# A change to a kernel

A Trainium2 kernel in raw Bass. Each change is traced through the code before it is run; then its result is given, and at the end why.

## The inputs

From the reference program:

~~~python
kernel_name = 'mk_decoder_postln_d1_seqx_r4_8e2ea2'
~~~

The reference program's inputs, by name, type and shape:

~~~text
x: float32 [32, 256, 256]
ctx_1024: float32 [32, 77, 256]
L0_attn_w_qkv: float32 [256, 768]
L0_attn_b_qkv: float32 [768]
L0_attn_w_proj: float32 [256, 256]
L0_attn_b_proj: float32 [256]
L0_xattn_w_q: float32 [256, 1024]
L0_xattn_w_k: float32 [256, 1024]
L0_xattn_w_v: float32 [256, 1024]
L0_xattn_w_o: float32 [1024, 256]
L0_ffn_k0: bool [512, 1024]
L0_ffn_k1: bool [1024, 1024]
L0_ffn_k2: bool [1024, 256]
L0_ffn_s0: float32 []
L0_ffn_s1: float32 []
L0_ffn_s2: float32 []
~~~

## The kernel

This version passes the check below. Parts that the changes do not touch are left out, as marked.

~~~python
from contextlib import ExitStack
import concourse.bass as bass
from concourse import mybir
F32 = mybir.dt.float32
F32R = mybir.dt.float32r
F16 = mybir.dt.float16
BF16 = mybir.dt.bfloat16
U8 = mybir.dt.uint8
ALU = mybir.AluOpType
ACT = mybir.ActivationFunctionType
AX_X = mybir.AxisListType.X
P = 128
# ... lines 13 to 17 left out
def decoder_layer(nc, x, ctx, w_qkv, b_qkv, w_proj, b_proj, w_q, w_k, w_v, w_o, k0, k1, k2, s0, s1, s2, out):
    B, S, D = x.shape
    SK = ctx.shape[1]
    H = 16
    HD = D // H
    XD = w_q.shape[1] // H
    F = k1.shape[0]
    KD = D // P
    TB = S // P
    NP = H // 2
    KX = w_q.shape[1] // P
    KF = F // P
    R1_SCALE = 1.0 / 16
    CT = 112
    GROUPS = (4, 4, 4, 4, 3, 3)
    TILE0 = tuple(sum(GROUPS[:n]) for n in range(len(GROUPS)))
    NG = len(GROUPS)
    N_CONST = 11
# ... lines 36 to 43 left out
    with ExitStack() as stack:
        def sb(name, shape, dt):
            return stack.enter_context(nc.sbuf_tensor(name, shape, dt))
        def sem(name):
            return stack.enter_context(nc.semaphore(name))
        wqkv_h = sb("wqkv_h", [P, KD, 3 * D], F32R)
        wqkv_l = sb("wqkv_l", [P, KD, 3 * D], F32R)
# ... lines 51 to 57 left out
        bias_qk = sb("bias_qk", [P, 2 * KD], F32)
        bias_v = sb("bias_v", [P, D], F32)
        bias_p = sb("bias_p", [P, TB, D], F32)
# ... lines 61 to 63 left out
        scal = sb("scal", [P, 3], F32)
# ... lines 65 to 76 left out
        q_st = sb("q_st", [P, NP, S], F32R)
        k_bd = sb("k_bd", [P, NP, 2, S], F32R)
        v = sb("v", [P, TB, H, 2 * HD], F32)
        k2_bd = sb("k2_bd", [P, KX, 2 * SK], F32)
        with ExitStack() as first:
            def sb1(name, shape, dt):
                return first.enter_context(nc.sbuf_tensor(name, shape, dt))
            stage = sb1("stage", [P, KD * H * XD], F32)
            c_in = [sb1(f"c_in{n}", [CT, 4, D], F32) for n in range(2)]
            with ExitStack() as loaded:
                wk, wv, wo = (loaded.enter_context(nc.sbuf_tensor(name, [P, KD * H * XD], F32)) for name in ("wk", "wv", "wo"))
                wk, wv = (w[:].rearrange("p (k n) -> p k n", k=KD) for w in (wk, wv))
                wo = wo[:].rearrange("p (k n) -> p k n", k=KX)
# ... lines 90 to 101 left out
        x_in = sb("x_in", [P, TB, D], F32)
        xb = sb("xb", [P, TB, D], F32)
        xt_h = sb("xt_h", [P, KD, S], F32R)
        xt_l = sb("xt_l", [P, KD, S], F32R)
# ... lines 106 to 108 left out
        qk_h = p2t[:, 0, 0:2 * KD, :]
        qk_l = p2t[:, 0, 2 * KD:4 * KD, :]
# ... lines 111 to 135 left out
        ps = stack.enter_context(nc.psum_tensor("ps", [P, 8, 512], F32))
        w_in = [[sem(f"w_in{n}_{c}") for c in range(2)] for n in range(3)] + [sem(f"w_in{n}") for n in (3, 4)]
        kb_in = [sem(f"kb_in{n}") for n in range(2)]
        small_in = sem("small_in")
        c_loaded = [sem(f"c_loaded{n}") for n in range(2)]
        k_saved = [sem(f"k_saved{n}") for n in range(4)]
        vo_saved = [[sem(f"vo_saved{n}_{c}") for c in range(2)] for n in range(2)]
        zero_saved = sem("zero_saved")
        x_loaded = sem("x_loaded")
        k2_loaded = sem("k2_loaded")
        vo_loaded = sem("vo_loaded")
        q_stacked = sem("q_stacked")
        k_stacked = sem("k_stacked")
# ... lines 149 to 152 left out
        const_pool = sem("const_pool")
        w_high = [sem(f"w_high{n}") for n in range(5)]
        w_low = [sem(f"w_low{n}") for n in range(5)]
        w_bin = sem("w_bin")
        coef = sem("coef")
        pe_ct, pe_k2, pe_v2, pe_vp = (sem("pe_" + n) for n in "ct k2 v2 vp".split())
        a_ct, a_k2, a_v2, a_vp = (sem("a_" + n) for n in "ct k2 v2 vp".split())
        d_ct, d_v2, d_vp = (sem("d_" + n) for n in "ct v2 vp".split())
        pe_xt, pe_qk, pe_v, pe_x2t = (sem("pe_" + n) for n in "xt qk v x2t".split())
# ... lines 162 to 164 left out
        a_xt, a_qk, a_x2t, a_nm, a_p, a_o, a_oh = (sem("a_" + n) for n in "xt qk x2t nm p o oh".split())
        a_x1t, a_q2, a_e2, a_p2t, a_vo, a_r0, a_r1, a_y3 = (
            sem("a_" + n) for n in "x1t q2 e2 p2t vo r0 r1 y3".split())
        d_xt, d_qk, d_v, d_x2t, d_mx, d_rc, d_on, d_ol, d_y1, d_x1, d_x1t = (
# ... lines 169 to 183 left out
        zero_d = nc.dram_tensor("zero_scratch", [2, NP, S], F32, kind="Internal").ap()
        block = stack.enter_context(nc.Block())
        stage_q = stage[:].rearrange("p (k n) -> p k n", k=KD)
        stage_qkv = stage[:, 0:KD * 3 * D].rearrange("p (k n) -> p k n", k=KD)
        stage_p = stage[:, KD * 3 * D:].rearrange("p (k n) -> p k n", k=KD)
        kb0 = stage[:, 0:KD * F // 2].bitcast(U8).rearrange("p (k n) -> p k n", k=2 * KD)
        kb2 = stage[:, KD * F // 2:KD * F // 2 + KF * D // 4].bitcast(U8).rearrange("p (k n) -> p k n", k=KF)
        kb1 = stage[:].bitcast(U8).rearrange("p (k n) -> p k n", k=KF)
        def qkv_pieces(dst):
            pieces = [(stage_qkv[:, :, 2 * D:], dst[:, :, 2 * D:])]
            for kk in range(KD):
                for m in range(2 * KD):
                    src = stage_qkv[:, kk, (m // 2) * D:(m // 2 + 1) * D].rearrange("p (n e d) -> p e d n", e=2, d=HD)
                    pieces.append((src[:, m % 2], dst[:, kk, m * P:(m + 1) * P].rearrange("p (d n) -> p d n", n=NP)))
            return pieces
        def first_part(w, c):
            if w.shape[1] == KX:
                return w[:, 0:2, :] if c == 0 else w[:, 2:, :]
            return w[:, :, 0:2 * P] if c == 0 else w[:, :, 2 * P:]
        CONTEXT_WEIGHTS = ((wv, wv_h, wv_l), (wk, wk_h, wk_l), (wo, wo_h, wo_l))
# ... lines 204 to 217 left out
        VO_CHUNKS = ((P, 0, VT - 1), (LAST_ROWS, VT - 1, VT + 1), (P, VT + 1, 2 * VT))
        P2T_UNITS = ((0, 1), (2, 3), (4,))
        @block.sync
        def _(sp):
            def load_ctx(g):
                if g >= 2:
                    sp.wait_ge(pe_ct, g - 1)
                n = GROUPS[g]
                rows = ctx_rows[TILE0[g] * CT:(TILE0[g] + n) * CT, :]
                sp.dma_start(c_in[g % 2][:, 0:n, :], rows.rearrange("(a p) d -> p a d", p=CT))\
                  .then_inc(c_loaded[g % 2], 16)
            def save_keys(g, j):
                k = KX * g + j
                n = GROUPS[g] * CT
                sp.wait_ge(a_k2, k + 1)
                sp.dma_start(k2_d[j, :, TILE0[g] * CT:TILE0[g] * CT + n], k_out[k % 4][:, 0:n])\
                  .then_inc(k_saved[k % 4], 16)
            def save_value_outputs(g, j):
                k = KX * g + j
                for c, ready in enumerate((a_vp, d_vp)):
                    tiles = min(2, GROUPS[g] - 2 * c)
                    row = (TILE0[g] + 2 * c) * CT
                    sp.wait_ge(ready, k + 1)
# ... lines 241 to 296 stand in the diff
                    sp.dma_start(k2_bd[64 * e:64 * e + 64, :, e * SK:(e + 1) * SK],
                                 k2_d[:, 64 * e:64 * e + 64, rows].rearrange("m p t -> p m t")).then_inc(k2_loaded, 16)
            def load_value_outputs(i):
                for g in range(2):
# ... lines 301 to 306 left out
            def load(j):
                sp.wait_ge(pe_xt, nth(j, 1, 0))
                sp.wait_ge(g_xb, nth(j, 1, 0))
                sp.dma_start(x_in[:], x_rows[bass.ds(j * S, S), :].rearrange("(b p) d -> p b d", p=P))\
                  .then_inc(x_loaded, 16)
            def query_stacks(j):
                if not (isinstance(j, int) and j == 0):
                    sp.wait_ge(pe_st, nth(j, NP, 0))
                sp.wait_ge(a_qk, nth(j, 4, 2))
                sp.dma_start(q_st[ROW_M:64 + ROW_M + 1:64, :, :].bitcast(F32), zero_d).then_inc(q_stacked, 16)
                for e in range(2):
                    for r in (64 * e, 64 * e + HD):
                        sp.dma_start(q_st[r:r + HD, :, :].bitcast(F32), qk_h[:, e, :].bitcast(F32)).then_inc(q_stacked, 16)
                sp.wait_ge(d_qk, nth(j, 4, 2))
                for e in range(2):
                    r = 64 * e + 2 * HD
                    sp.dma_start(q_st[r:r + HD, :, :].bitcast(F32), qk_l[:, e, :].bitcast(F32)).then_inc(q_stacked, 16)
            def key_stacks(j):
                sp.wait_ge(a_qk, nth(j, 4, 4))
                for e in range(2):
                    for r in (64 * e, 64 * e + 2 * HD):
                        sp.dma_start(k_bd[r:r + HD, :, e, :].bitcast(F32), qk_h[:, KD + e, :].bitcast(F32)).then_inc(k_stacked, 16)
                sp.wait_ge(d_qk, nth(j, 4, 4))
                for e in range(2):
                    r = 64 * e + HD
                    sp.dma_start(k_bd[r:r + HD, :, e, :].bitcast(F32), qk_l[:, KD + e, :].bitcast(F32)).then_inc(k_stacked, 16)
            def stack_max(j, half):
                sp.wait_ge(a_nm, nth(j, 2, half + 1))
                sp.wait_ge(q_stacked, nth(j, 112, 112))
                for e in range(2):
                    sp.dma_start(q_st[64 * e + ROW_M:64 * e + ROW_M + 1, 4 * half:4 * half + 4, :].bitcast(F32),
                                 neg_max[e::2, half, :].bitcast(F32)).then_inc(max_stacked[half], 16)
# ... lines 339 to 345 stand in the diff
                    sp.wait_ge(pe_o2, nth(i, 1, 0))
                load_value_outputs(i)
                stack_max(i, 1)
                if more:
                    query_stacks(i + 1)
                    key_stacks(i + 1)
                if g is not None:
                    store(g)
                if more:
                    stack_max(i + 1, 0)
            def store(f):
# ... lines 357 to 365 stand in the diff
                attention(i, i - 2)
            attention(B - 1, B - 3, more=False)
            store(B - 2)
            store(B - 1)
            sp.wait_ge(stored, 16 * B)
        @block.gpsimd
        def _(pool):
            pool.memset(ident[:], 0.0).then_inc(const_pool, 1)
            pool.wait_ge(const_pool, 1)
            pool.affine_select(out=ident[:], in_=ident[:], compare_op=ALU.not_equal, fill=1.0, base=0,
                               pattern=[[-1, P]], channel_multiplier=1).then_inc(const_pool, 1)
            pool.memset(q_st[:].bitcast(F32), 0.0).then_inc(const_pool, 1)
            pool.memset(k_bd[:].bitcast(F32), 0.0).then_inc(const_pool, 1)
            pool.memset(k2_bd[:], 0.0).then_inc(const_pool, 1)
            pool.memset(causal[:], 0.0).then_inc(const_pool, 1)
            pool.memset(minus_half[:], -0.5).then_inc(const_pool, 1)
            pool.memset(v[:], 1.0).then_inc(const_pool, 1)
            pool.wait_ge(const_pool, 8)
            pool.affine_select(out=causal[:, P:], in_=causal[:, P:], compare_op=ALU.is_ge, fill=MASKED, base=0,
                               pattern=[[-1, P]], channel_multiplier=1).then_inc(const_pool, 1)
            pool.wait_ge(const_pool, 9)
            for e in range(2):
                pool.memset(k_bd[64 * e + 32:64 * e + 64, :, e, :].bitcast(F32), 1.0).then_inc(const_pool, 1)
                pool.wait_ge(const_pool, 10 + e)
            pool.wait_ge(small_in, 16 * 10)
            def biased(j):
                pool.wait_ge(x_loaded, nth(j, 16, 16))
                pool.tensor_tensor(xb[:], x_in[:], bias_p[:], ALU.add).then_inc(g_xb, 1)
            def attention(i, f, g, more=True):
                for n in range(NP):
                    pool.wait_ge(a_p, nth(i, NP, n + 1))
# ... lines 397 to 404 left out
                for n, (rows, n0, n1) in enumerate(VO_CHUNKS):
                    pool.wait_ge(a_vo, nth(i, 3, n + 1))
                    pool.tensor_tensor(vo_l[0:rows, n0:n1, :], vo[0:rows, n0:n1, :],
                                       vo_h[0:rows, n0:n1, :].bitcast(F32), ALU.subtract).then_inc(g_vo, 1)
# ... lines 409 to 432 left out
        def _(act):
            def context_weights_high(n, c):
                act.wait_ge(w_in[n][c], 16)
                w, w_h, _ = CONTEXT_WEIGHTS[n]
                act.activation(first_part(w_h, c), first_part(w, c), ACT.Copy).then_inc(w_high[n], 1)
            def split_high(job):
                act.wait_ge(w_in[job], 48 if job == 3 else 16)
                for src, dst in split_pieces(job, 0):
                    last = act.activation(dst, src, ACT.Copy, scale=SPLIT_SCALE[job])
                last.then_inc(w_high[job], 1)
            def ctx_high(g):
# ... lines 444 to 448 left out
                act.activation(ct_h[g % 2][:, :, 0:n], ps[:, 0:KD, 0:n], ACT.Copy).then_inc(a_ct, 1)
            def keys_out(g, j):
# ... lines 451 to 453 left out
                if k >= 4:
                    act.wait_ge(k_saved[k % 4], 16 * (k // 4))
                act.activation(k_out[k % 4][:, 0:n], ps[:, 2, 0:n], ACT.Copy).then_inc(a_k2, 1)
            def values_high(g, j):
# ... lines 458 to 462 left out
                act.activation(v2t_h[k % 2][:, 0:n], ps[:, 3, 0:n], ACT.Copy).then_inc(a_v2, 1)
            def value_outputs_out(g, j):
                k = KX * g + j
                act.wait_ge(pe_vp, 2 * k + 1)
                if k >= 2:
                    act.wait_ge(vo_saved[k % 2][0], 16 * (k // 2))
                act.activation(vo_out[k % 2][:, 0:2, :].rearrange("p a (e d) -> p e a d", e=2),
                               ps[0:CT, 4:6, :].rearrange("p e (a d) -> p e a d", a=2), ACT.Copy).then_inc(a_vp, 1)
# ... lines 471 to 487 stand in the diff
                if not first_f:
                    act.wait_ge(stored, nth(f, 16, 0))
                act.activation(y3[:], x2[:], ACT.Copy).then_inc(a_y3, 1)
            def cross_queries(i, u):
                act.wait_ge(pe_q2, nth(i, 4, u + 1))
                act.activation(q2[:, 2 * u:2 * u + 2, :], ps[:, 6 + u % 2, :], ACT.Copy).then_inc(a_q2, 1)
# ... lines 494 to 501 left out
            def cross_probs(i, g, c):
                act.wait_ge(pe_p2t, nth(i, 6, 3 * g + c + 1))
                tiles = P2T_UNITS[c]
                rows, n0 = tile_rows(tiles[0]), tile_at(g, tiles[0])
                act.activation(p2t_h[0:rows, n0:n0 + len(tiles), :], ps[0:rows, p2t_bank(g, c), 0:len(tiles) * S],
                               ACT.Copy).then_inc(a_p2t, 1)
            def value_outputs_high(i, n):
                if n == 0:
                    act.wait_ge(vo_loaded, nth(i, 64, 64))
                rows, n0, n1 = VO_CHUNKS[n]
                act.activation(vo_h[0:rows, n0:n1, :], vo[0:rows, n0:n1, :], ACT.Copy).then_inc(a_vo, 1)
            def self_probs(i, n):
                act.wait_ge(pe_st, nth(i, NP, n + 1))
# ... lines 515 to 518 left out
            def self_output(i, m):
                act.wait_ge(pe_pv, nth(i, 4, 2 * m + 2))
                act.activation(o_raw[:, 2 * m:2 * m + 2, :], ps[:, 2, :], ACT.Copy).then_inc(a_o, 1)
# ... lines 522 to 524 left out
            def self_output_high(i, m):
                act.wait_ge(d_on, nth(i, 2, m + 1))
                act.activation(o_h[:, m, :], o_c[:, m, :], ACT.Copy).then_inc(a_oh, 1)
            def attention(i, first, f, first_f=False, more=True):
# ... lines 529 to 578 left out
                if not first:
# ... lines 580 to 582 left out
                if not first:
                    relu(0, r1_h, pe_z1, a_r1, f, 2)
                cross_probs(i, 1, 2)
                if more:
                    negated_max(i + 1, 0)
                if not first:
                    relu(1, r1_h, pe_z1, a_r1, f, 3)
            def transposed_x2(f):
                act.wait_ge(pe_x2t, nth(f, 1, 1))
                act.activation(x2t_h[:], ps[:, 0, :], ACT.Copy).then_inc(a_x2t, 1)
# ... lines 593 to 596 left out
            for g in range(NG):
                for j in range(KX):
                    values_high(g, j)
                    if j:
                        value_outputs_out(g, j - 1)
                    elif g:
                        value_outputs_out(g - 1, KX - 1)
# ... lines 604 to 609 stand in the diff
                        context_weights_high(2, 1)
# ... lines 611 to 621 stand in the diff
                attention(i, False, i - 1)
            attention(B - 1, False, B - 2, more=False)
            transposed_x2(B - 1)
            for u in range(4):
                relu(u % 2, r0_h, pe_z0, a_r0, B - 1, u)
# ... lines 627 to 630 left out
        def _(dve):
            def context_weights_low(n, c):
                dve.wait_ge(w_high[n], c + 1)
                w, w_h, w_l = CONTEXT_WEIGHTS[n]
                dve.tensor_tensor(first_part(w_l, c), first_part(w, c), first_part(w_h, c).bitcast(F32),
                                  ALU.subtract).then_inc(w_low[n], 1)
            def split_low(job):
                dve.wait_ge(w_high[job], 1)
                for (src, dst), (_, top) in zip(split_pieces(job, 1), split_pieces(job, 0)):
                    if SPLIT_SCALE[job] == 1.0:
                        last = dve.tensor_tensor(dst, src, top.bitcast(F32), ALU.subtract)
                    else:
                        last = dve.scalar_tensor_tensor(dst, src, SPLIT_SCALE[job], top.bitcast(F32),
                                                        ALU.mult, ALU.subtract)
                last.then_inc(w_low[job], 1)
            def ctx_low(g):
                n = GROUPS[g] * CT
                dve.wait_ge(a_ct, g + 1)
# ... lines 649 to 651 left out
                dve.tensor_tensor(ct_l[g % 2][:, :, 0:n], ps[:, 0:KD, 0:n], ct_h[g % 2][:, :, 0:n].bitcast(F32),
                                  ALU.subtract).then_inc(d_ct, 1)
# ... lines 654 to 661 left out
            def value_outputs_out(g, j):
# ... lines 663 to 665 left out
                if k >= 2:
                    dve.wait_ge(vo_saved[k % 2][1], 16 * (k // 2))
                dve.tensor_copy(vo_out[k % 2][:, 2:2 + tiles, :].rearrange("p a (e d) -> p e a d", e=2),
                                ps[0:CT, 6:8, 0:tiles * D].rearrange("p e (a d) -> p e a d", a=tiles)).then_inc(d_vp, 1)
            def layer_norm_stats(n, y, i):
                if n == 2:
                    dve.wait_ge(d_y3, nth(i, 2, 2))
                for b in range(TB):
                    dve.bn_stats(stats[:, n, b, :], y[:, b, :]).then_inc(d_bn[n], 1)
                for b in range(TB):
# ... lines 676 to 678 left out
            def layer_norm_apply(n, dst, y, done, i):
                dve.wait_ge(g_rs[n], nth(i, 1, 1))
                for b in range(TB):
                    dve.tensor_scalar(dst[:, b, :], y[:, b, :], mv[:, n, b, 0:1], rstd[:, n, b:b + 1],
                                      ALU.subtract, ALU.mult).then_inc(done, 1)
            def relu_low(bank, r_h, r_l, high_done, done, f, u):
# ... lines 685 to 691 stand in the diff
                    for b in range(TB):
                        k = 2 * h + b
                        width = (b + 1) * P
                        if not (isinstance(i, int) and i == 0 and k < 4):
# ... lines 696 to 717 stand in the diff
                dve.wait_ge(s_packed[m], nth(i, 16, 16))
                dve.reciprocal(s_c[:, m, :], s_c[:, m, :]).then_inc(d_rc, 1)
                dve.wait_ge(o_packed[m], nth(i, 16, 16))
                dve.wait_ge(d_rc, nth(i, 2, m + 1))
# ... lines 722 to 735 left out
            def cross_probs_low(i, g, c):
                dve.wait_ge(a_p2t, nth(i, 6, 3 * g + c + 1))
                tiles = P2T_UNITS[c]
                rows, n0 = tile_rows(tiles[0]), tile_at(g, tiles[0])
                dve.tensor_tensor(p2t_l[0:rows, n0:n0 + len(tiles), :].rearrange("p a b -> p (a b)"),
                                  ps[0:rows, p2t_bank(g, c), 0:len(tiles) * S],
                                  p2t_h[0:rows, n0:n0 + len(tiles), :].rearrange("p a b -> p (a b)").bitcast(F32),
                                  ALU.subtract).then_inc(d_p2t, 1)
            def attention(i, first, f, g, more=True):
                if not first:
# ... lines 746 to 841 left out
            def coefficients():
                dve.wait_ge(small_in, 16 * 10)
                dve.tensor_scalar(tmp2[:], scal[:, 0:2], 0.0, None, ALU.is_lt).then_inc(coef, 1)
                dve.wait_ge(coef, 1)
                dve.scalar_tensor_tensor(sgn[:], scal[:, 0:2], 0.0, tmp2[:], ALU.is_gt, ALU.subtract).then_inc(coef, 1)
# ... lines 847 to 850 left out
                dve.tensor_tensor(tmp2[:], scal[:, 0:2], sgn[:], ALU.mult).then_inc(coef, 1)
                dve.wait_ge(coef, 6)
                dve.scalar_tensor_tensor(ffn_coef[:, 3:4], tmp2[:, 0:1], tmp2[:, 1:2], scal[:, 2:3],
# ... lines 854 to 857 left out
            def binary_weights(n):
                dve.wait_ge(kb_in[n], 16 * (2 - n))
                if n == 0:
                    dve.tensor_tensor(w0[:], kb0[:, 0:KD, :], kb0[:, KD:2 * KD, :], ALU.subtract).then_inc(w_bin, 1)
                    dve.tensor_scalar(w2[:], kb2, 2.0, -1.0, ALU.mult, ALU.add).then_inc(w_bin, 1)
                else:
                    for c in range(2):
                        dve.tensor_scalar(w1[:, c * KF // 2:(c + 1) * KF // 2, :], kb1[:, c * KF // 2:(c + 1) * KF // 2, :],
                                          ffn_coef[:, 1:2], ffn_coef[:, 2:3], ALU.mult, ALU.add).then_inc(w_bin, 1)
                    dve.wait_ge(w_bin, 4)
                    dve.tensor_scalar(w0[:], w0[:], ffn_coef[:, 0:1], None, ALU.mult).then_inc(w_bin, 1)
# ... lines 869 to 872 left out
            for g in range(NG):
                for j in range(KX):
                    values_low(g, j)
                    if j:
                        value_outputs_out(g, j - 1)
                    elif g:
# ... lines 879 to 884 stand in the diff
                        context_weights_low(2, 1)
                if g == 0:
                    coefficients()
                if g < 2:
                    split_low(g + 3)
# ... lines 890 to 902 stand in the diff
                attention(i, False, i - 1, i - 2)
            attention(B - 1, False, B - 2, B - 3, more=False)
            ffn_sum(B - 2, 0)
            transposed_x2(B - 1)
# ... lines 907 to 918 left out
        def _(pe):
            pe.wait_ge(const_pool, 2)
            def ctx_transposes(g):
                pe.wait_ge(c_loaded[g % 2], 16 * (g // 2 + 1))
                if g >= 1:
                    pe.wait_ge(a_ct, g)
                    pe.wait_ge(d_ct, g)
# ... lines 926 to 930 left out
            def context_keys(g, m):
                k = KX * g + m
                n = GROUPS[g] * CT
                if g == 0:
                    pe.wait_ge(w_low[1], 1 if m < 2 else 2)
                if k >= 1:
                    pe.wait_ge(a_k2, k)
# ... lines 938 to 954 left out
            def value_outputs(g, m):
# ... lines 956 to 959 left out
                for c, read in enumerate((a_vp, d_vp)):
                    if k >= 1:
                        pe.wait_ge(read, k)
                    for a in range(2 * c, min(2 * c + 2, GROUPS[g])):
                        for n, (v2t, w) in enumerate(((v2t_h, wo_h), (v2t_h, wo_l), (v2t_l, wo_h))):
                            for e in range(2):
                                half = slice(64 * e, 64 * e + 64)
# ... lines 967 to 970 left out
            def transposes(src, bank, i, done):
                for kk in range(KD):
                    for b in range(TB):
                        last = pe.transpose(ps[:, bank, kk * S + b * P:kk * S + (b + 1) * P],
                                            src[:, b, kk * P:(kk + 1) * P], ident[:])
                last.then_inc(done, 1)
            def weights_by_tokens(dst, w_h, w_l, cols, a_h, a_l, low_ready=None):
                for n, (w, a) in enumerate(((w_h, a_h), (w_l, a_h), (w_h, a_l))):
                    if n == 2 and low_ready:
                        pe.wait_ge(*low_ready)
                    for kk in range(KD):
                        last = pe.matmul(dst, w[:, kk, cols], a[:, kk, :], start=kk == 0 and n == 0,
                                         stop=kk == KD - 1 and n == 2)
                return last
            def tokens_by_weights(dst, a_h, a_l, b, w_h, w_l, cols):
                rows = slice(b * P, (b + 1) * P)
                for n, (a, w) in enumerate(((a_h, w_h), (a_h, w_l), (a_l, w_h))):
                    for kk in range(KD):
                        last = pe.matmul(dst, a[:, kk, rows], w[:, kk, cols], start=kk == 0 and n == 0,
                                         stop=kk == KD - 1 and n == 2)
                return last
            def layer0(f, m):
# ... lines 993 to 998 left out
                for half, x2t in enumerate((x2t_h, x2t_l)):
                    for kk in range(KD):
                        last = pe.matmul(ps[:, u % 2, (m % 2) * S:(m % 2 + 1) * S], w0[:, kk, m * P:(m + 1) * P],
                                         x2t[:, kk, :], start=half == 0 and kk == 0, stop=half == 1 and kk == KD - 1)
                if m % 2:
                    last.then_inc(pe_z0, 1)
            def layer1(f, q):
# ... lines 1006 to 1013 left out
                for kk in (2 * part, 2 * part + 1):
                    dst = ps[:, u % 2, (m % 2) * S:(m % 2 + 1) * S]
                    pe.matmul(dst, w1[:, kk, m * P:(m + 1) * P], r0_h[:, kk, :], start=kk == 0, stop=False)
                    last = pe.matmul(dst, w1[:, kk, m * P:(m + 1) * P], r0_l[:, kk, :], start=False, stop=kk == KF - 1)
                if q % 8 == 7:
                    last.then_inc(pe_z1, 1)
            def layer2(f, b, blocks=range(KF)):
                if b == 0 and blocks[0] == 0:
                    pe.wait_ge(d_r1, nth(f, 4, 4))
                rows = slice(b * P, (b + 1) * P)
                for kk in blocks:
                    pe.matmul(ps[:, b, 0:D], r1_h[:, kk, rows], w2[:, kk, :], start=kk == 0, stop=False)
                    last = pe.matmul(ps[:, b, 0:D], r1_l[:, kk, rows], w2[:, kk, :], start=False, stop=kk == KF - 1)
                if kk == KF - 1:
                    last.then_inc(pe_z2, 1)
# ... lines 1029 to 1039 stand in the diff
                    pe.wait_ge(max_stacked[n // 4], nth(i, 32, 32))
                if n >= 2:
                    pe.wait_ge(a_p, nth(i, NP, n - 1))
                for e in range(2):
                    for kb in (1, 0):
                        last = pe.matmul(ps[:, 4 + 2 * (n % 2) + e, (1 - kb) * S:(2 - kb) * S],
                                         k_bd[:, n, e, kb * P:(kb + 1) * P], q_st[:, n, :], start=True, stop=True)
                last.then_inc(pe_st, 1)
            def values(i, g):
                pe.wait_ge(g_p, nth(i, NP, 2 * g + 2))
                if g == 0:
                    pe.wait_ge(a_nm, nth(i, 2, 2))
                if g == 2:
                    pe.wait_ge(a_o, nth(i, 2, 1))
                c = (g % 2) * S
                for b in range(TB):
                    for j in range(4):
                        src = pr[:, (2 * g + j // 2) % 4, j % 2, (1 - b) * P:(3 - 2 * b) * P]
# ... lines 1058 to 1086 stand in the diff
            def cross_queries(i, u):
                if u >= 2:
                    pe.wait_ge(a_q2, nth(i, 4, u - 1))
                for t in (2 * u, 2 * u + 1):
                    last = weights_by_tokens(ps[:, 6 + u % 2, (t % 2) * S:(t % 2 + 1) * S], wq_h, wq_l,
                                             slice(t * P, (t + 1) * P), xt_h, xt_l,
                                             (d_x1t, nth(i, 1, 1)) if t == 0 else None)
                last.then_inc(pe_q2, 1)
            def cross_scores(i, t):
# ... lines 1096 to 1099 left out
                for b in range(TB):
# ... lines 1101 to 1103 left out
            def cross_transposes(i, g, c):
# ... lines 1105 to 1110 left out
                for n in P2T_UNITS[c]:
                    rows = tile_rows(n)
                    for b in range(TB):
                        probs_in = p2[:, b, g].rearrange("p t h -> p (t h)")[:, n * P:n * P + rows]
                        last = pe.transpose(ps[0:rows, p2t_bank(g, c), (n % 2) * S + b * P:(n % 2) * S + (b + 1) * P],
                                            probs_in, ident[:])
                last.then_inc(pe_p2t, 1)
            def cross_output(i, g, c):
# ... lines 1119 to 1124 left out
                for n in P2T_UNITS[c]:
                    rows, at = tile_rows(n), tile_at(g, n)
# ... lines 1127 to 1246 left out
            for g in range(NG):
                pe.wait_ge(a_ct, g + 1)
                pe.wait_ge(d_ct, g + 1)
                for j in range(KX):
                    context_values(g, j)
                    if j:
                        value_outputs(g, j - 1)
                    elif g:
                        value_outputs(g - 1, KX - 1)
# ... lines 1256 to 1274 stand in the diff
            attention(1, 0, None)
            with pe.Fori(2, B - 1) as i:
                attention(i, i - 1, i - 2)
            attention(B - 1, B - 2, B - 3, more=False)
            for b in range(TB):
# ... lines 1280 to 1286 left out
            for b in range(TB):
# ... lines 1288 to 1302 left out
    shape = tuple(inputs["x"].shape)
# ... lines 1304 to 1307 left out
~~~

## The check

Each version is built for the chip and then run in the instruction-level simulator with its race detector on. The run must end, and the outputs must be finite and agree with the reference within bounds. A version can fail by a data race, a semaphore race, a deadlock, NaN or inf, wrong values, a read of memory that it has not written, or a refusal by the build. The simulator fills memory that was never written with NaN and refuses most reads of bytes that still belong to an earlier tile.

## Change 1, to the kernel above

~~~diff
--- before.py
+++ after.py
@@ -241,56 +241,6 @@
                     sp.dma_start(vo_d[j // 4, row:row + tiles * CT, (j % 4) * 512:(j % 4 + 1) * 512]
                                  .rearrange("(a p) f -> p a f", p=CT), vo_out[k % 2][:, 2 * c:2 * c + tiles, :])\
                       .then_inc(vo_saved[k % 2][c], 16)
-            load_ctx(0)
-            for c in range(2):
-                for n, w in enumerate((w_v, w_k)):
-                    sp.dma_start(first_part(CONTEXT_WEIGHTS[n][0], c),
-                                 first_part(w.rearrange("(k p) n -> p k n", p=P), c)).then_inc(w_in[n][c], 16)
-                rows = slice(0, 2 * P) if c == 0 else slice(2 * P, KX * P)
-                sp.dma_start(first_part(wo, c), w_o[rows, :].rearrange("(k p) n -> p k n", p=P))\
-                  .then_inc(w_in[2][c], 16)
-            load_ctx(1)
-            sp.dma_start(stage_qkv, w_qkv.rearrange("(k p) n -> p k n", p=P)).then_inc(w_in[3], 16)
-            for e in range(2):
-                sp.dma_start(stage_p[e::2], w_proj.rearrange("(k e p) n -> e p k n", e=2, p=64)[e]).then_inc(w_in[3], 16)
-            for m in range(2 * KD):
-                src = b_qkv[(m // 2) * D:(m // 2 + 1) * D].rearrange("(p e d) -> e d p", e=2, d=HD)[m % 2]
-                sp.dma_start(bias_qk[:, m:m + 1], src, allow_slow_non_contiguous=True).then_inc(small_in, 16)
-            sp.dma_start(bias_v[:], b_qkv[2 * D:3 * D].partition_broadcast(P)).then_inc(small_in, 16)
-            for b in range(TB):
-                sp.dma_start(bias_p[:, b, :], b_proj.partition_broadcast(P)).then_inc(small_in, 16)
-            for n, s in enumerate((s0, s1, s2)):
-                sp.dma_start(scal[:, n:n + 1], s.partition_broadcast(P)).then_inc(small_in, 16)
-            sp.wait_ge(const_pool, N_CONST)
-            sp.dma_start(zero_d, q_st[0:2, :, :].bitcast(F32)).then_inc(zero_saved, 16)
-            for g in range(NG):
-                for j in range(KX):
-                    if j:
-                        save_value_outputs(g, j - 1)
-                    elif g:
-                        save_value_outputs(g - 1, KX - 1)
-                    save_keys(g, j)
-                if g + 2 < NG:
-                    load_ctx(g + 2)
-                if g == 0:
-                    sp.wait_ge(w_low[3], 1)
-                    sp.dma_start(stage_q, w_q.rearrange("(k p) n -> p k n", p=P)).then_inc(w_in[4], 16)
-                if g == 1:
-                    sp.wait_ge(w_low[4], 1)
-                    sp.dma_start(kb0, k0.rearrange("(k p) n -> p k n", p=P)).then_inc(kb_in[0], 16)
-                    sp.dma_start(kb2, k2.rearrange("(k p) n -> p k n", p=P)).then_inc(kb_in[0], 16)
-                if g == 2:
-                    sp.wait_ge(w_bin, 2)
-                    sp.dma_start(kb1, k1.rearrange("(k p) n -> p k n", p=P)).then_inc(kb_in[1], 16)
-            save_value_outputs(NG - 1, KX - 1)
-            for n in range(4):
-                sp.wait_ge(k_saved[n], 16 * (KX * NG // 4))
-            for n in range(2):
-                for c in range(2):
-                    sp.wait_ge(vo_saved[n][c], 16 * (KX * NG // 2))
-            sp.wait_ge(w_bin, 4)
-            sp.wait_ge(zero_saved, 16)
-            sp.dma_start(x_in[:], x[0].rearrange("(b p) d -> p b d", p=P)).then_inc(x_loaded, 16)
             def load_keys(i):
                 rows = bass.ds(i * SK, SK)
                 for e in range(2):
@@ -339,7 +289,13 @@
             def attention(i, g, first=False, more=True):
                 if more:
                     load(i + 1)
-                if not first:
+                if first:
+                    for n in range(4):
+                        sp.wait_ge(k_saved[n], 16 * (KX * NG // 4))
+                    for n in range(2):
+                        for c in range(2):
+                            sp.wait_ge(vo_saved[n][c], 16 * (KX * NG // 2))
+                else:
                     sp.wait_ge(pe_s2, nth(i, KX, 0))
                 load_keys(i)
                 if not first:
@@ -357,9 +313,57 @@
                 sp.wait_ge(d_out, nth(f, 2, 2))
                 sp.dma_start(out_rows[bass.ds(f * S, S), :].rearrange("(b p) d -> p b d", p=P), y3[:])\
                   .then_inc(stored, 16)
-            query_stacks(0)
-            key_stacks(0)
-            stack_max(0, 0)
+            load_ctx(0)
+            for c in range(2):
+                for n, w in enumerate((w_v, w_k)):
+                    sp.dma_start(first_part(CONTEXT_WEIGHTS[n][0], c),
+                                 first_part(w.rearrange("(k p) n -> p k n", p=P), c)).then_inc(w_in[n][c], 16)
+                rows = slice(0, 2 * P) if c == 0 else slice(2 * P, KX * P)
+                sp.dma_start(first_part(wo, c), w_o[rows, :].rearrange("(k p) n -> p k n", p=P))\
+                  .then_inc(w_in[2][c], 16)
+            load_ctx(1)
+            sp.dma_start(stage_qkv, w_qkv.rearrange("(k p) n -> p k n", p=P)).then_inc(w_in[3], 16)
+            for e in range(2):
+                sp.dma_start(stage_p[e::2], w_proj.rearrange("(k e p) n -> e p k n", e=2, p=64)[e]).then_inc(w_in[3], 16)
+            for m in range(2 * KD):
+                src = b_qkv[(m // 2) * D:(m // 2 + 1) * D].rearrange("(p e d) -> e d p", e=2, d=HD)[m % 2]
+                sp.dma_start(bias_qk[:, m:m + 1], src, allow_slow_non_contiguous=True).then_inc(small_in, 16)
+            sp.dma_start(bias_v[:], b_qkv[2 * D:3 * D].partition_broadcast(P)).then_inc(small_in, 16)
+            for b in range(TB):
+                sp.dma_start(bias_p[:, b, :], b_proj.partition_broadcast(P)).then_inc(small_in, 16)
+            for n, s in enumerate((s0, s1, s2)):
+                sp.dma_start(scal[:, n:n + 1], s.partition_broadcast(P)).then_inc(small_in, 16)
+            sp.wait_ge(const_pool, N_CONST)
+            sp.dma_start(zero_d, q_st[0:2, :, :].bitcast(F32)).then_inc(zero_saved, 16)
+            for g in range(NG):
+                for j in range(KX):
+                    if j:
+                        save_value_outputs(g, j - 1)
+                    elif g:
+                        save_value_outputs(g - 1, KX - 1)
+                    save_keys(g, j)
+                    if (g, j) == (4, 1):
+                        sp.wait_ge(w_bin, 4)
+                        sp.dma_start(x_in[:], x[0].rearrange("(b p) d -> p b d", p=P)).then_inc(x_loaded, 16)
+                    if (g, j) == (4, 5):
+                        sp.wait_ge(zero_saved, 16)
+                        query_stacks(0)
+                        key_stacks(0)
+                    if (g, j) == (5, 6):
+                        stack_max(0, 0)
+                if g + 2 < NG:
+                    load_ctx(g + 2)
+                if g == 0:
+                    sp.wait_ge(w_low[3], 1)
+                    sp.dma_start(stage_q, w_q.rearrange("(k p) n -> p k n", p=P)).then_inc(w_in[4], 16)
+                if g == 1:
+                    sp.wait_ge(w_low[4], 1)
+                    sp.dma_start(kb0, k0.rearrange("(k p) n -> p k n", p=P)).then_inc(kb_in[0], 16)
+                    sp.dma_start(kb2, k2.rearrange("(k p) n -> p k n", p=P)).then_inc(kb_in[0], 16)
+                if g == 2:
+                    sp.wait_ge(w_bin, 2)
+                    sp.dma_start(kb1, k1.rearrange("(k p) n -> p k n", p=P)).then_inc(kb_in[1], 16)
+            save_value_outputs(NG - 1, KX - 1)
             attention(0, None, first=True)
             attention(1, None)
             with sp.Fori(2, B - 1) as i:
@@ -471,17 +475,18 @@
             def relu(bank, r_h, pe_z, done, f, u):
                 act.wait_ge(pe_z, nth(f, 4, u + 1))
                 act.activation(r_h[:, 2 * u:2 * u + 2, :], ps[:, bank, :], ACT.Relu).then_inc(done, 1)
-            def transposed_x(j):
+            def transposed_x(j, bank=3):
                 act.wait_ge(pe_xt, nth(j, 1, 1))
-                act.activation(xt_h[:], ps[:, 3, :], ACT.Copy).then_inc(a_xt, 1)
-            def queries_keys(j, u):
+                act.activation(xt_h[:], ps[:, bank, :], ACT.Copy).then_inc(a_xt, 1)
+            def queries_keys(j, u, bank=3):
                 act.wait_ge(pe_qk, nth(j, 2, u + 1))
                 for m in (2 * u, 2 * u + 1):
-                    act.activation(qk_h[:, m, :], ps[:, 3, (m % 2) * S:(m % 2 + 1) * S], ACT.Identity,
+                    act.activation(qk_h[:, m, :], ps[:, bank, (m % 2) * S:(m % 2 + 1) * S], ACT.Identity,
                                    bias=bias_qk[:, m:m + 1]).then_inc(a_qk, 1)
-            def negated_max(j, half):
+            def negated_max(j, half, place=None):
                 act.wait_ge(pe_mt, nth(j, 2, half + 1))
-                src = ps[0:H // 2, (7, 2)[half], 0:S]
+                bank, at = place or ((7, 2)[half], 0)
+                src = ps[0:H // 2, bank, at:at + S]
                 act.activation(neg_max[:, half, :], src, ACT.Copy, scale=-1.0).then_inc(a_nm, 1)
             def residual(f, first_f):
                 act.wait_ge(d_x2, nth(f, 2, 2))
@@ -604,6 +609,15 @@
                     keys_out(g, j)
                     if j == 1 and g + 1 < NG:
                         ctx_high(g + 1)
+                    if (g, j) == (4, 2):
+                        transposed_x(0, 0)
+                    if (g, j) == (4, 3):
+                        act.wait_ge(small_in, 16 * 10)
+                        queries_keys(0, 0, 1)
+                    if (g, j) == (4, 4):
+                        queries_keys(0, 1, 0)
+                    if (g, j) == (5, 6):
+                        negated_max(0, 0, (0, S))
                     if g == 0 and j == 0:
                         context_weights_high(0, 1)
                         context_weights_high(1, 1)
@@ -611,11 +625,6 @@
                 if g < 2:
                     split_high(g + 3)
             value_outputs_out(NG - 1, KX - 1)
-            transposed_x(0)
-            act.wait_ge(small_in, 16 * 10)
-            queries_keys(0, 0)
-            queries_keys(0, 1)
-            negated_max(0, 0)
             attention(0, True, None)
             attention(1, False, 0, first_f=True)
             with act.Fori(2, B - 1) as i:
@@ -685,7 +694,7 @@
                 dve.wait_ge(high_done, nth(f, 4, u + 1))
                 dve.scalar_tensor_tensor(r_l[:, 2 * u:2 * u + 2, :], ps[:, bank, :].rearrange("p (a t) -> p a t", a=2),
                                          0.0, r_h[:, 2 * u:2 * u + 2, :], ALU.max, ALU.subtract).then_inc(done, 1)
-            def self_max(i, n):
+            def self_max(i, n, bank=2):
                 dve.wait_ge(pe_sq, nth(i, NP, n + 1))
                 for e in range(2):
                     h = 2 * n + e
@@ -696,22 +705,22 @@
                             dve.wait_ge(d_mx, nth(i, 2 * H, k - 3))
                         dve.sem_inc(passed_dve, 1)
                         dve.tensor_tensor_reduce(out=junk[:, e, b * P:b * P + width],
-                                                 in0=ps[:, 2 + b, e * width:(e + 1) * width],
+                                                 in0=ps[:, bank + b, e * width:(e + 1) * width],
                                                  in1=causal[:, (1 - b) * P:], scale=1.0, scalar=LOWEST,
                                                  op0=ALU.add, op1=ALU.max, accum_out=row_max[:, b, h:h + 1])\
                            .then_inc(d_mx, 1)
-            def transposed_x(j):
+            def transposed_x(j, bank=3):
                 dve.wait_ge(a_xt, nth(j, 1, 1))
-                dve.tensor_tensor(xt_l[:].rearrange("p a b -> p (a b)"), ps[:, 3, :],
+                dve.tensor_tensor(xt_l[:].rearrange("p a b -> p (a b)"), ps[:, bank, :],
                                   xt_h[:].rearrange("p a b -> p (a b)").bitcast(F32), ALU.subtract).then_inc(d_xt, 1)
-            def queries_keys(j, m):
+            def queries_keys(j, m, bank=3):
                 dve.wait_ge(a_qk, nth(j, 4, 2 * (m // 2) + 2))
-                dve.scalar_tensor_tensor(qk_l[:, m, :], ps[:, 3, (m % 2) * S:(m % 2 + 1) * S],
+                dve.scalar_tensor_tensor(qk_l[:, m, :], ps[:, bank, (m % 2) * S:(m % 2 + 1) * S],
                                          bias_qk[:, m:m + 1], qk_h[:, m, :].bitcast(F32),
                                          ALU.add, ALU.subtract).then_inc(d_qk, 1)
-            def self_values(j):
+            def self_values(j, bank=3):
                 dve.wait_ge(pe_v, nth(j, 1, 1))
-                dve.tensor_tensor(v[:, :, :, 0::2], ps[:, 3, :].rearrange("p (b h d) -> p b h d", b=TB, d=HD),
+                dve.tensor_tensor(v[:, :, :, 0::2], ps[:, bank, :].rearrange("p (b h d) -> p b h d", b=TB, d=HD),
                                   bias_v[:].rearrange("p (h d) -> p h d", d=HD).unsqueeze(1).to_broadcast([P, TB, H, HD]),
                                   ALU.add).then_inc(d_v, 1)
             def self_output(i, m):
@@ -879,6 +888,16 @@
                         value_outputs_out(g - 1, KX - 1)
                     if j == 1 and g + 1 < NG:
                         ctx_low(g + 1)
+                    if (g, j) == (4, 2):
+                        dve.wait_ge(const_pool, N_CONST)
+                        transposed_x(0, 0)
+                    if (g, j) in ((4, 3), (4, 4)):
+                        for m in (2 * j - 6, 2 * j - 5):
+                            queries_keys(0, m, 4 - j)
+                    if (g, j) == (4, 5):
+                        self_values(0, 1)
+                    if g == 5 and j >= 1:
+                        self_max(0, j - 1, 0)
                     if g == 0 and j == 0:
                         context_weights_low(0, 1)
                         context_weights_low(1, 1)
@@ -890,13 +909,7 @@
                 if g in (2, 3):
                     binary_weights(g - 2)
             value_outputs_out(NG - 1, KX - 1)
-            dve.wait_ge(const_pool, N_CONST)
-            transposed_x(0)
-            for m in range(4):
-                queries_keys(0, m)
-            self_values(0)
-            for n in range(NP):
-                self_max(0, n)
+            self_max(0, NP - 1, 0)
             attention(0, True, None, None)
             attention(1, False, 0, None)
             with dve.Fori(2, B - 1) as i:
@@ -1029,11 +1042,11 @@
             def transposed_x2(f):
                 pe.wait_ge(d_x2, nth(f, 2, 2))
                 transposes(x2, 0, f, pe_x2t)
-            def scores_by_query(i, n):
+            def scores_by_query(i, n, bank=2):
                 if n >= 1:
                     pe.wait_ge(d_mx, nth(i, 2 * H, 4 * n))
-                pe.matmul(ps[:, 2, 0:2 * P], q_st[:, n, 0:P], k_bd[:, n, :, 0:P], start=True, stop=True)
-                pe.matmul(ps[:, 3, :], q_st[:, n, P:S], k_bd[:, n, :, :], start=True, stop=True)\
+                pe.matmul(ps[:, bank, 0:2 * P], q_st[:, n, 0:P], k_bd[:, n, :, 0:P], start=True, stop=True)
+                pe.matmul(ps[:, bank + 1, :], q_st[:, n, P:S], k_bd[:, n, :, :], start=True, stop=True)\
                   .then_inc(pe_sq, 1)
             def scores_by_key(i, n):
                 if n % 4 == 0:
@@ -1058,29 +1071,30 @@
                         last = pe.matmul(ps[32 * j:32 * j + 32, 2, c + b * P:c + S], v[:, b, 4 * g + j, :], src,
                                          start=b == 0, stop=b == 1)
                 last.then_inc(pe_pv, 1)
-            def transposed_inputs(j):
+            def transposed_inputs(j, bank=3):
                 pe.wait_ge(x_loaded, nth(j, 16, 16))
-                transposes(x_in, 3, j, pe_xt)
-            def queries_keys(j, u):
+                transposes(x_in, bank, j, pe_xt)
+            def queries_keys(j, u, bank=3):
                 if u == 0:
                     pe.wait_ge(a_xt, nth(j, 1, 1))
                     pe.wait_ge(d_xt, nth(j, 1, 1))
                 else:
                     pe.wait_ge(d_qk, nth(j, 4, 2))
                 for m in (2 * u, 2 * u + 1):
-                    last = weights_by_tokens(ps[:, 3, (m % 2) * S:(m % 2 + 1) * S], wqkv_h, wqkv_l,
+                    last = weights_by_tokens(ps[:, bank, (m % 2) * S:(m % 2 + 1) * S], wqkv_h, wqkv_l,
                                              slice(m * P, (m + 1) * P), xt_h, xt_l)
                     if m % 2:
                         last.then_inc(pe_qk, 1)
-            def self_values(j):
+            def self_values(j, bank=3):
                 pe.wait_ge(d_qk, nth(j, 4, 4))
                 for b in range(TB):
-                    last = tokens_by_weights(ps[:, 3, b * D:(b + 1) * D], xt_h, xt_l, b, wqkv_h, wqkv_l,
+                    last = tokens_by_weights(ps[:, bank, b * D:(b + 1) * D], xt_h, xt_l, b, wqkv_h, wqkv_l,
                                              slice(2 * D, 3 * D))
                 last.then_inc(pe_v, 1)
-            def transposed_max(j, half):
+            def transposed_max(j, half, place=None):
                 pe.wait_ge(d_mx, nth(j, 2 * H, H * (half + 1)))
-                dst = ps[0:H // 2, (7, 2)[half], 0:S]
+                bank, at = place or ((7, 2)[half], 0)
+                dst = ps[0:H // 2, bank, at:at + S]
                 for b in range(TB):
                     last = pe.transpose(dst[:, b * P:(b + 1) * P], row_max[:, b, 8 * half:8 * half + 8], ident[:])
                 last.then_inc(pe_mt, 1)
@@ -1256,19 +1270,31 @@
                     context_keys(g, j)
                     if j == 1 and g + 1 < NG:
                         ctx_transposes(g + 1)
+                    if (g, j) == (4, 2):
+                        pe.wait_ge(a_ct, NG)
+                        pe.wait_ge(d_ct, NG)
+                        transposed_inputs(0, 0)
+                    if (g, j) == (4, 3):
+                        pe.wait_ge(w_low[3], 1)
+                        queries_keys(0, 0, 1)
+                    if (g, j) == (4, 4):
+                        queries_keys(0, 1, 0)
+                    if (g, j) == (4, 5):
+                        self_values(0, 1)
+                    if (g, j) == (5, 1):
+                        pe.wait_ge(const_pool, N_CONST)
+                        pe.wait_ge(d_v, 1)
+                        pe.wait_ge(q_stacked, 112)
+                        pe.wait_ge(k_stacked, 96)
+                    if (g, j) == (5, 6):
+                        transposed_max(0, 0, (0, S))
+                    if g == 5 and j >= 1:
+                        scores_by_query(0, j - 1, 0)
             value_outputs(NG - 1, KX - 1)
-            pe.wait_ge(const_pool, N_CONST)
-            transposed_inputs(0)
-            pe.wait_ge(w_low[3], 1)
-            queries_keys(0, 0)
-            queries_keys(0, 1)
-            self_values(0)
-            pe.wait_ge(d_v, 1)
-            pe.wait_ge(q_stacked, 112)
-            pe.wait_ge(k_stacked, 96)
-            for n in range(NP):
-                scores_by_query(0, n)
-            transposed_max(0, 0)
+            scores_by_query(0, NP - 1, 0)
+            pe.wait_ge(a_k2, KX * NG)
+            pe.wait_ge(a_vp, KX * NG)
+            pe.wait_ge(d_vp, KX * NG)
             pe.wait_ge(w_low[4], 1)
             pe.wait_ge(w_bin, 5)
             attention(0, None, None)
~~~

### Trace

1. Hunks in order.
 - SP: the prologue moves below the helper definitions. The `k_saved`/`vo_saved` waits move from before the `x_in` load into `attention(0, first=True)`. The `x_in` load goes to (4,1), the stacks to (4,5), `stack_max(0,0)` to (5,6).
 - ACT: `bank`/`place` parameters are added. `transposed_x`, `queries_keys` and `negated_max` move to (4,2), (4,3), (4,4) and (5,6).
 - DVE: `bank` parameters are added. Transposed x, qk low, values and maxima move to (4,2) through (5,7); n=7 comes after the loop.
 - PE: the same stages move into banks 0 and 1. `transposed_max(0,0,(0,S))` goes at (5,6). The tail gains waits on `a_k2`, `a_vp`, `d_vp`.

2. Sizes. `ps[:, 3, :]` holds b, h, d, so TB·D = 512. `xt_h[:]`, of KD·S elements, is filled from one 512-wide bank. With TB = 2, S = D = 256, KD = 2, HD = 16, NP = 8. `first_part` splits the KX axis at 2, and j=6 and the n=7 remainder fit KX = 8: j=1..7 of group 5 handle n=0..6, and the tail handles n=7. None is skipped or repeated.

3. Does the early `x_in` load hit live staging? `stage` is KD·H·XD·4 = 8192 B if XD = 64, and `x_in`, `xb`, `xt_h`, `xt_l` take 2048 B each, 8192 B together. If they reuse `stage`, `sp.wait_ge(w_bin, 4)` matters: two increments come from kb0/kb2 and two from the kb1 pieces, so the last `kb1` read is over. That closes `stage`.

4. Does `qk_h`/`qk_l` inside `p2t` meet `c_in`? The last `c_in` reader is `ctx_transposes(5)` at PE (4,1). At (4,2) PE waits `a_ct` and `d_ct` for NG = 6, each of which follows those transposes, and `pe_qk` comes later still. ACT and DVE write qk only after it, so a `c_in` overlap is ordered.

5. What did the removed `k_saved`/`vo_saved` waits also protect? The `x_in` load used to follow them, so every later write did too. Now `junk`, `row_max`, `neg_max` and the first attention buffers may be written while `vo_out` saves are in flight. Their allocations are left out, so no overlap can be shown. For `k2_d` the waits still stand before `load_keys(i)`.

6. Deadlock? SP at (4,1) waits `w_bin` 4, which DVE gives in `binary_weights(1)` after group 3, fed by `kb_in[1]` issued after group 2. PE (4,2) waits `a_ct` 6, given by ACT at (4,1). PE (5,1) waits `q_stacked` 112 and `k_stacked` 96. SP issues them at (4,5), needing `a_qk` 4 and `d_qk` 4, produced at (4,4). Query stacks give 1+4+2 = 7 DMAs, 112; key stacks give 4+2 = 6, 96. At (5,6), SP needs `a_nm` 1, from ACT at (5,6), from `pe_mt`, from `d_mx` 16, which DVE reaches at (5,4). No cycle shows.

7. Banks in group 4. Context transposes use banks 0:2, keys 2, values 3, value outputs 4 to 7.
 - x transposes go to bank 0 after `a_ct`/`d_ct` 6.
 - qk u=0 goes to bank 1 after `a_xt`, `d_xt`.
 - u=1 goes to bank 0 after `d_qk` 2; its old readers are covered by the `a_xt`/`d_xt` waits.
 - Values go to bank 1 after `d_qk` 4. DVE uses `4 - j`: j=3 gives bank 1, j=4 gives bank 0, matching PE.
 Scores n=0 take banks 0 and 1 after `d_v` 1. Group 4 is ordered.

8. Group 5, normal scores. `scores_by_query(0,n,0)` waits `d_mx` ≥ 4n, the full count of the preceding pair's four reductions. For n=1 that is 4, for n=4 it is 16, for n=7 it is 28. Score against reduction is ordered.

9. Group 5, j=6: is the transpose into bank 0 ordered with the reductions? PE issued scores n=4 at (5,5). At (5,6) it runs `transposed_max(0, 0, (0, S))` before scores n=5. Its wait is `d_mx` ≥ H·1 = 16, which covers n=0..3 only. Its output is `ps[0:8, 0, 256:512]`. DVE `self_max(0,4,0)` reads `ps[:, 0, 0:128]` and `ps[:, 0, 128:256]`, all partitions including 0 to 7. The bytes are disjoint but bank and quadrant are the same.

10. Does other PE work order it? `value_outputs(5,5)` has k = 45 and waits `d_vp` ≥ 45, which is DVE's `value_outputs_out(5,4)`. In DVE's queue at (5,5) that stands before `self_max(0,4)`. `context_keys(5,6)` shows `a_k2` only. Parts of `context_values` and `value_outputs` are left out, but the DVE product they need is the value low part of (5,5) or before, also ahead of `self_max(0,4)`. No printed line closes this.

11. The read side of that transpose. ACT at (5,6) waits `pe_mt` 1 and reads `ps[0:8, 0, 256:512]` in `negated_max`. PE proceeds from `transposed_max` straight to `scores_by_query(0,5,0)`, whose wait is `d_mx` ≥ 20, with nothing on `a_nm`. Its first matmul writes `ps[:, 0, 0:256]`. ACT's read and PE's write of bank 0, quadrant 0, are therefore unordered. After `pe_sq`, DVE `self_max(0,5,0)` also reads bank 0 with no wait on ACT's read. This pair needs none of the left-out lines: transpose and scores are adjacent in PE's queue and both waits are printed.

12. Is a disjoint column range enough? The Trainium skill's PSUM page says that two engines on one bank and 32-partition quadrant at once collide even at disjoint columns, reads against reads included, and asks for guarding by bank × quadrant. Previously half 0 used bank 7, while scores used 2 and 3, so `d_mx` 16 sufficed. The choice of column S in bank 0 protects bytes, not the bank.

13. Operand legality. The `place` source is an fp32 PSUM read on ACT and an fp32 transpose into PSUM at partition 0; 256+256 columns end exactly at 512. No refusal or out-of-bounds access follows. Data values would be intact if the bank accesses did not collide.

14. Weighing. The semaphore counts hold and the stages progress. The faults met are in group 5, j=6: PE's transpose against DVE's n=4 reads, then ACT's `negated_max` read against PE's n=5 score write in bank 0. Nothing printed orders the latter on any schedule. The possible overlap with `vo_out` would be the same kind of fault. The forecast is a PSUM bank conflict reported as a data race.

Verdict before the run: it fails with a data race (chance of passing: 22 in 100).

### Result

The version failed with a data race.

~~~text
PsumBankConflict: PSUM bank conflict (core 0): PE WRITE(ps) and the earlier DVE READ(ps) both use PSUM bank 0, partitions 0-31, and nothing orders them: the earlier instruction is DVE instruction #170 and engine PE is only synchronized with DVE instructions through #165.
Prior Instruction I-2465 : DVE TENSOR_TENSOR_REDUCE_ADD_MAX out=[dt.bfloat16@junk_set+384:[[768, 128], [1, 128]], dt.float32@row_max_set+9:[[32, 128], [1, 1]]] in=[dt.float32@ps_set+128:[[4096, 128], [1, 128]], dt.bfloat16@causal_set+128:[[256, 128], [1, 128]], -300000000000000000000000000000000000000, 1] isa_opcode=174 verify=True op_name=TENSOR_TENSOR_REDUCE_ADD_MAX rd1_en=True subdim=0 shape=CustomDveShape.TTSS imm2=0.0 row=1 perf_max=0 stateful=False 
Current Instruction I-5571 :  PE Matmult wait:S[d_mx]>=16 out=[dt.float32@ps_set+256:[[4096, 8], [1, 128]]] in=[dt.float32@ident_set:[[128, 128], [1, 128]], dt.float32@row_max_set:[[32, 128], [1, 8]]] start_tensor_calc=True stop_tensor_calc=True is_transpose=True tile_size=(128, 32) tile_position=(0, 0) 
~~~

## Trying a fix

Step 9 found it: `ps_set+256` is PE's transpose, waiting `d_mx` 16; `ps_set+128` with `row_max_set+9` is DVE's n=4, head 9 read. The repair needs `d_mx` 20 before the transpose, and for step 11's second conflict `a_nm` 1 before scores n=5.

~~~diff
--- before.py
+++ after.py
@@ -1288,5 +1288,7 @@
                         pe.wait_ge(k_stacked, 96)
                     if (g, j) == (5, 6):
+                        pe.wait_ge(d_mx, 20)
                         transposed_max(0, 0, (0, S))
+                        pe.wait_ge(a_nm, 1)
                     if g == 5 and j >= 1:
                         scores_by_query(0, j - 1, 0)
~~~

Count 20 covers the four reductions of each n=0..4. DVE reaches it at (5,5) from scores already issued. ACT gives `a_nm` 1 after `pe_mt`, needing no later PE work, so no cycle arises. DVE's n=5 reads follow through `pe_sq`. The remaining risk is an overlap of attention buffers with unfinished `vo_out` or `k_out` saves, whose allocations are left out. That makes passing likely, not certain. Chance of passing: 75 in 100.

The patched version passed the check.

The run confirms that the two waits close both conflicts and that no deadlock follows; it did not test either wait alone, and the patched version was not run on a chip. The patch cures the fault and keeps the change. `scores_by_query(0, 5, 0)` already waited for `d_mx` 20, so the first wait only asks for it earlier. PE gives up running on past ACT's maxima read. Raising the wait inside `transposed_max` would also bind its other calls.

## Why change 1 failed

The deciding rule is in the Trainium skill's PSUM page: two engines must be ordered per bank and 32-partition quadrant, whatever the columns. Before the change, half 0 was transposed in bank 7 while scores used banks 2 and 3, so `d_mx` 16 was enough.

A chip would be harmed whenever the accesses overlap: that page gives a collision error and mostly wrong data for the reader (not run).

The trace in hindsight. The forecast was right. Step 9 decided it, and step 10 rightly found that `d_vp` 45 comes from a copy queued before the n=4 reads. Step 11's second fault, ACT's read against the n=5 scores, stood in the failing code but was not reported, the run having stopped earlier; the patched version closes it with the `a_nm` wait. Steps 4 and 5 leaned on left-out allocations. Step 5's doubt about `vo_out` is settled for the simulator only, since the patched version keeps those waits moved and passed.

To carry over. When a PSUM output is moved into a bank that other stages are using, recount every wait for that bank and quadrant, against each access of another engine before and after it, reads as well as writes; disjoint columns do not separate two engines.
